# A change to a kernel

A Trainium2 kernel in Tile. Each change is traced through the code before it is run; then its result is given, and at the end why.

## The inputs

From the reference program:

~~~python
kernel_name = 'mk_cond_resid_d2_seqx_r4_1578d0'
~~~

The reference program's inputs, by name, type and shape:

~~~text
x: float32 [8, 256, 1024]
condB_coeff: float32 [8]
itok_B_0_23: int32 [8]
mask_Bx4096x4096_ik1: int32 [8, 1024, 1024]
L0_cond_W: float32 [1024, 1024]
L0_cond_b: float32 [1024]
L1_cond_W: float32 [1024, 1024]
L1_cond_b: float32 [1024]
L1_cond_lora_As: float32 [32, 1024, 16]
L1_cond_lora_Bs: float32 [32, 16, 1024]
~~~

## The kernel

This version passes the check below.

~~~python
from contextlib import ExitStack, nullcontext
from itertools import chain, islice
import concourse.bass as bass
import concourse.tile as tile
from concourse import mybir
from concourse._compat import with_exitstack
from concourse.masks import make_identity
F32 = mybir.dt.float32
I32 = mybir.dt.int32
AF = mybir.ActivationFunctionType
ALU = mybir.AluOpType
P = 128
OH = 512
CG = 2
OQ = 256
BY_HALF = 3
SEVEN = (3, 4, 5, 6, 7)
SCALING = 2.0
@with_exitstack
def kernel_body(
    ctx: ExitStack,
    tc: tile.TileContext,
    xT: bass.AP,
    coeff: bass.AP,
    itok: bass.AP,
    mask: bass.AP,
    w0T: bass.AP,
    b0: bass.AP,
    w1T: bass.AP,
    b1: bass.AP,
    lora_a: bass.AP,
    lora_b: bass.AP,
    outT: bass.AP,
):
    nc = tc.nc
    B, NG, _, _, T = xT.shape
    R = lora_b.shape[1]
    SLOTS = lora_b.shape[0]
    D = lora_b.shape[2]
    NC = D // P
    TPH = OH // P
    GB = 4
    NGROUP = B // GB
    S = 32
    const = ctx.enter_context(tc.tile_pool(name="const", bufs=1))
    mpool = ctx.enter_context(tc.tile_pool(name="mask", bufs=3))
    wpool = ctx.enter_context(tc.tile_pool(name="weff", bufs=3))
    xpool = ctx.enter_context(tc.tile_pool(name="x", bufs=2))
    ypool = ctx.enter_context(tc.tile_pool(name="y", bufs=1))
    tpool = ctx.enter_context(tc.tile_pool(name="T", bufs=6))
    spool = ctx.enter_context(tc.tile_pool(name="t", bufs=8))
    lpool = ctx.enter_context(tc.tile_pool(name="leaf", bufs=7))
    qpool = ctx.enter_context(tc.tile_pool(name="q", bufs=10))
    bpool = ctx.enter_context(tc.tile_pool(name="lb", bufs=1))
    dram = ctx.enter_context(tc.tile_pool(name="dram", bufs=1, space=bass.MemoryType.DRAM))
    psum = ctx.enter_context(tc.tile_pool(name="ps", bufs=8, space=bass.MemoryType.PSUM))
    c_row = const.tile([1, B], F32, tag="c_row", name="c_row")
    nc.scalar.dma_start(c_row, coeff)
    one_row = const.tile([1, P], F32, tag="one_row", name="one_row")
    nc.vector.memset(one_row, 1.0)
    h_sb = const.tile([P, T], F32, tag="h", name="h_sb")
    nc.vector.memset(h_sb, 0.0)
    idle_ps = psum.tile([P, T], F32, tag="ps", name="idle_ps")
    def idle(n: int):
        for _ in range(n):
            nc.tensor.matmul(idle_ps, lhsT=h_sb[:, :P], rhs=h_sb, start=True, stop=True)
    idle(1)
    c_ps = psum.tile([P, B], F32, tag="ps", name="c_ps")
    spread = nc.tensor.matmul(c_ps, lhsT=one_row, rhs=c_row, start=True, stop=True)
    with tc.issue_after(spread.ins):
        idle(3)
    two_c = const.tile([P, B], F32, tag="two_c", name="two_c")
    nc.vector.tensor_scalar_mul(two_c, c_ps, 2.0)
    neg_c = const.tile([P, B], F32, tag="neg_c", name="neg_c")
    nc.vector.tensor_scalar_mul(neg_c, c_ps, -1.0)
    itok_sb = const.tile([1, B], I32, tag="itok", name="itok_sb")
    b0_sb = const.tile([P, NC], F32, tag="b0", name="b0_sb")
    lb_pad = const.tile([P, D], F32, tag="lb", name="lb_pad")
    ones = const.tile([1, T], F32, tag="ones", name="ones")
    nc.gpsimd.memset(ones, 1.0)
    def begin_adapters(late):
        nc.vector.tensor_copy(lb_pad[:, :1], late)
        nc.vector.tensor_copy(h_sb[:, :1], late)
        nc.gpsimd.memset(lb_pad, 0.0)
        nc.gpsimd.memset(h_sb, 0.0)
        for i in range(GB):
            one = slice(i * S + R, i * S + R + 1)
            nc.gpsimd.dma_start(lb_pad[one, :], b1)
            nc.gpsimd.dma_start(h_sb[one, :], ones)
    ident = const.tile([P, P], F32, tag="ident", name="ident")
    make_identity(nc, ident)
    x_sb, m_sb, weff, raw, weff_at = {}, {}, {}, {}, {}
    anchors = {}
    w0_sb = const.tile([P, NC, D], F32, tag="w0", name="w0_sb")
    by_half = [(h, g) for h in range(2) for g in range(NG)]
    by_seven = [(0, 0), (0, 1), (0, 2), (0, 3), (1, 2), (1, 0), (1, 3), (1, 1)]
    pieces = [(0, None, c) for c in range(NC)]
    pieces += [(b, h, g) for b in range(1, B) for h, g in (by_seven if b in SEVEN else by_half)]
    def pair(name):
        return qpool.tile([P, 2, CG, OQ], F32, tag="q", name=name)
    def parts(k: int):
        return [slice(i, i + 1) for i in range(2)] if k < BY_HALF else [slice(0, 2)]
    def part(a, i: int):
        flat = a.rearrange("p i f -> (p i f)")
        return flat.rearrange("(i p f) -> i p f", i=2, p=P)[i]
    def w0_of(k: int):
        b, h, g = pieces[k]
        if b == 0:
            return w0_sb[:, g, :].rearrange("p (h o) -> p h o", h=2)
        return w0_sb[:, g * CG : (g + 1) * CG, h * OH : (h + 1) * OH]
    W1_ORDER = [
        (2 * i + u, 2 * j + v)
        for i, j in ((0, 0), (0, 1), (1, 1), (1, 0))
        for u in range(2)
        for v in range(2)
    ]
    def load(k: int):
        b, h, g = pieces[k]
        m_sb[k] = mpool.tile([P, 2, OH], I32, tag="m", name=f"m_{k}")
        last = (k + 1) % (GB * 2 * NG) == 0
        pairs = [(m_sb[k], mask[b, g if b == 0 else h * NG + g])]
        if b == 0:
            pairs.append((w0_of(k), w0T[g]))
        x_pair = g // CG if b == 0 and g % CG == 0 else g if h == 0 else None
        if x_pair is not None:
            x = x_sb[b, x_pair] = xpool.tile([P, CG, T], F32, tag=f"x{x_pair}", name=f"x_{b}_{x_pair}")
        if k < BY_HALF:
            for i in range(2):
                for t, a in pairs:
                    nc.sync.dma_start(t[:, i], part(a, i))
                if k == 0 and i == 0:
                    nc.scalar.dma_start(x[:, 0], part(xT[0, 0], 0))
                elif k == 0:
                    nc.sync.dma_start(x[:, 1], part(xT[0, 0], 1))
                elif x_pair is not None and i == 0:
                    nc.sync.dma_start(x, xT[b, x_pair])
        else:
            for t, a in pairs:
                sent = nc.sync.dma_start(t, a)
            if last:
                anchors["masks"] = sent
            if x_pair is not None:
                nc.sync.dma_start(x, xT[b, x_pair])
        if k == NG:
            nc.sync.dma_start(b0_sb, b0)
        if k == 2 * NG:
            nc.sync.dma_start(itok_sb, itok)
        for n, (q, r) in enumerate(W1_ORDER):
            if k == 0 and r % 2 == 0:
                two = pair(f"w1_{q}_{r // 2}")
                raw[q, r], raw[q, r + 1] = two[:, 0], two[:, 1]
            if k == 2 * NG + n // 2:
                nc.sync.dma_start(raw[q, r], w1T[q, r])
    def build(k: int):
        b, h, g = pieces[k]
        if k == 2 * NG:
            for c in range(NC):
                d = w0_sb[:, c, c * P : (c + 1) * P]
                with tc.issue_after(weff_at[k - 1].ins):
                    nc.vector.tensor_add(d, d, ident)
        if b not in SEVEN or (h == 0 and g < 3):
            pool, tag = wpool, "w"
        elif g >= NG // 2 or b < GB:
            pool, tag = tpool, "T"
        else:
            pool, tag = qpool, "q"
        w = pool.tile([P, CG, OH], F32, tag=tag, name=f"w_{k}")
        m = m_sb.pop(k)
        for i in parts(k):
            nc.scalar.activation(
                w[:, i], m[:, i], AF.Identity, bias=neg_c[:, b : b + 1], scale=two_c[:, b : b + 1]
            )
            weff_at[k] = nc.vector.tensor_add(w[:, i], w[:, i], w0_of(k)[:, i])
            anchors["weights"] = weff_at[k]
        weff[k] = w
    LOADS_AHEAD = 4
    BUILDS_AHEAD = 2
    n_pieces = len(pieces)
    def bank(name):
        return psum.tile([P, 2, T], F32, tag="ps", name=name)
    def first_layer(b: int, h: int, y, beside):
        ps = [bank(f"ps1_{b}_{h}_{i}") for i in range(TPH // 2)]
        for g in range(NG):
            k = (b * 2 + h) * NG + g
            if k + LOADS_AHEAD < n_pieces:
                load(k + LOADS_AHEAD)
            if k + BUILDS_AHEAD < n_pieces and pieces[k + BUILDS_AHEAD][0] not in SEVEN:
                build(k + BUILDS_AHEAD)
            w = weff.pop(k)
            for c in range(CG):
                for j in range(TPH):
                    first = g == 0 and c == 0
                    nc.tensor.matmul(
                        ps[j // 2][:, j % 2, :],
                        lhsT=w[:, c, j * P : (j + 1) * P],
                        rhs=x_sb[b, g][:, c, :],
                        start=first and j % 2 == 0,
                        stop=g == NG - 1 and c == CG - 1,
                        skip_group_check=True,
                    )
            beside(k)
        for j in range(TPH):
            ot = h * TPH + j
            nc.scalar.activation(
                y[:, j, :], ps[j // 2][:, j % 2, :], AF.Identity, bias=b0_sb[:, ot : ot + 1]
            )
    def first_batch(y, beside):
        ps = [bank(f"ps1_0_{i}") for i in range(NC // 2)]
        for c in range(NC):
            load(c + LOADS_AHEAD)
            build(c + BUILDS_AHEAD)
            w = weff.pop(c)
            for ot in range(NC):
                h, j = divmod(ot, TPH)
                nc.tensor.matmul(
                    ps[ot // 2][:, ot % 2, :],
                    lhsT=w[:, h, j * P : (j + 1) * P],
                    rhs=x_sb[0, c // CG][:, c % CG, :],
                    start=c == 0 and ot % 2 == 0,
                    stop=c == NC - 1,
                    skip_group_check=True,
                )
            beside(c)
        with tc.issue_after(weff_at[NC - 1 + BUILDS_AHEAD].ins):
            for ot in range(NC):
                h, j = divmod(ot, TPH)
                nc.vector.scalar_tensor_tensor(
                    y[h][:, j, :],
                    ps[ot // 2][:, ot % 2, :],
                    b0_sb[:, ot : ot + 1],
                    x_sb[0, ot // CG][:, ot % CG, :],
                    ALU.add,
                    ALU.add,
                )
    H = T // 2
    class Seven:
        def __init__(self, b: int):
            self.b = b
            self.w, self.t = {}, {}
            self.ps = {}
        def block(self, i, j, a):
            k = self.b * 2 * NG + pieces[self.b * 2 * NG : (self.b + 1) * 2 * NG].index(
                (self.b, i, 2 * j + a)
            )
            if k + LOADS_AHEAD < n_pieces:
                with behind("leaves"):
                    load(k + LOADS_AHEAD)
            build(k)
            self.w[f"a{i + 1}{j + 1}", a] = weff.pop(k)
        def weight_sum(self, n, op, x, y, a):
            if self.b < GB and n in ("s3", "s4"):
                s = self.w[x, a]
            elif self.b < GB and n == "s1" and a == 0:
                s = tpool.tile([P, CG, OH], F32, tag="T", name=f"{n}_{self.b}_{a}")
            else:
                s = qpool.tile([P, CG, OH], F32, tag="q", name=f"{n}_{self.b}_{a}")
            self.w[n, a] = s
            anchors["weights"] = op(s, self.w[x, a], self.w[y, a])
        def tokens(self, c, v):
            return x_sb[self.b, c][:, :, v * H : (v + 1) * H]
        def token_sum(self, n):
            t = self.t[n] = lpool.tile([P, TPH, H], F32, tag="l", name=f"{n}_{self.b}")
            for a in range(2):
                o = t[:, 2 * a : 2 * a + 2, :]
                x, y = {
                    "t1": lambda: (self.tokens(a, 1), self.tokens(a, 0)),
                    "t2": lambda: (self.tokens(2 + a, 1), self.t["t1"][:, 2 * a : 2 * a + 2, :]),
                    "t3": lambda: (self.tokens(2 + a, 1), self.tokens(a, 1)),
                    "t4": lambda: (self.tokens(2 + a, 0), self.t["t2"][:, 2 * a : 2 * a + 2, :]),
                }[n]()
                with behind("weights") if self.b < GB else nullcontext():
                    nc.vector.tensor_sub(o, x, y)
        def operands(self):
            add, sub = nc.vector.tensor_add, nc.vector.tensor_sub
            for j in range(2):
                for a in range(2):
                    self.block(0, j, a)
                    yield
            self.token_sum("t1")
            yield
            self.token_sum("t2")
            yield
            for a in range(2):
                self.block(1, 1, a)
                yield
                self.block(1, 0, a)
                yield
                self.weight_sum("s1", add, "a21", "a22", a)
                yield
                self.weight_sum("s2", sub, "s1", "a11", a)
                yield
            self.token_sum("t3")
            yield
            for a in range(2):
                self.weight_sum("s3", sub, "a11", "a21", a)
                yield
            for a in range(2):
                self.weight_sum("s4", sub, "a12", "s2", a)
                yield
            self.token_sum("t4")
            yield
        STEPS = 20
        def half(self, dest, left, right, a, first=False):
            if first and a == 0:
                self.ps[dest] = psum.tile([P, TPH, H], F32, tag="ps", name=f"{dest}7_{self.b}")
            ps, w = self.ps[dest], self.w[left, a]
            for c in range(CG):
                if isinstance(right, str):
                    r = self.t[right][:, 2 * a + c, :]
                else:
                    r = self.tokens(2 * right[0] + a, right[1])[:, c, :]
                for j in range(TPH):
                    anchors["products"] = nc.tensor.matmul(
                        ps[:, j, :],
                        lhsT=w[:, c, j * P : (j + 1) * P],
                        rhs=r,
                        start=first and a == 0 and c == 0 and j == 0,
                        stop=False,
                        skip_group_check=True,
                    )
        def out(self, i, v):
            return self.y[i][:, :, v * H : (v + 1) * H]
        def with_bias(self, i, v, ps):
            for j in range(TPH):
                ot = i * TPH + j
                nc.scalar.activation(
                    self.out(i, v)[:, j, :], ps[:, j, :], AF.Identity, bias=b0_sb[:, ot : ot + 1]
                )
        def add(self, i, v, ps):
            anchors["weights"] = nc.vector.tensor_add(self.out(i, v), ps, self.out(i, v))
        def products(self):
            ps = self.ps
            for a in range(2):
                self.half("X", "a11", (0, 0), a, first=True)
                yield
            self.with_bias(0, 0, ps["X"])
            for a in range(2):
                self.half("Y", "a12", (1, 0), a, first=True)
                yield
            with behind("weights") if self.b < GB else nullcontext():
                self.add(0, 0, ps["Y"])
            for a in range(2):
                self.half("X", "s2", "t2", a)
                yield
            self.with_bias(0, 1, ps["X"])
            for a in range(2):
                self.half("Z", "s1", "t1", a, first=True)
                yield
            self.with_bias(1, 1, ps["Z"])
            for a in range(2):
                self.half("X", "s3", "t3", a)
                yield
            self.add(1, 1, ps["X"])
            for a in range(2):
                self.half("Z", "s4", (1, 1), a)
                yield
            self.add(0, 1, ps["Z"])
            for a in range(2):
                self.half("X", "a22", "t4", a)
                yield
            self.with_bias(1, 0, ps["X"])
        HALVES = 14
    OPERANDS_AHEAD = 10
    FREE_OPERANDS = 7
    def behind(what: str):
        return tc.issue_after(anchors[what].ins) if what in anchors else nullcontext()
    class Sevens:
        def __init__(self, batches):
            self.batches = [Seven(b) for b in batches]
            self.operands = (None for batch in self.batches for _ in batch.operands())
            self.made = 0
        def begin(self, early: int):
            while self.made < early:
                with behind("layer"):
                    next(self.operands, None)
                self.made += 1
        def run(self, y, between):
            for i, batch in enumerate(self.batches):
                batch.y = y[batch.b % GB]
                between(batch.b)
                self.run_one(i, batch)
        def run_one(self, i, batch):
            products = batch.products()
            for n in range(Seven.HALVES):
                want = i * Seven.STEPS + n * Seven.STEPS // Seven.HALVES + OPERANDS_AHEAD
                while self.made < want:
                    with behind("turn") if self.made >= FREE_OPERANDS else nullcontext():
                        next(self.operands, None)
                    self.made += 1
                next(products)
            for _ in products:
                pass
    leaf_at = {}
    def keep(outer, inner, t):
        leaf_at[outer, inner] = dram.tile(
            [P, CG, OQ], F32, tag=f"{outer}{inner}", name=f"leaf_{outer}_{inner}"
        )
        nc.gpsimd.dma_start(leaf_at[outer, inner], t)
    later = []
    def combine_weights():
        quads = {
            f"A{i + 1}{j + 1}": {
                (u, v): raw[2 * i + u, 2 * j + v] for u in range(2) for v in range(2)
            }
            for i in range(2)
            for j in range(2)
        }
        def add_identity(blocks):
            for u in range(2):
                for c in range(CG):
                    d = blocks[u, u][:, c, c * P : (c + 1) * P]
                    nc.vector.tensor_add(d, d, ident)
                    yield
        def inner(name, blocks, own, place=None):
            a11, a12, a21, a22 = (blocks[u, v] for u in range(2) for v in range(2))
            s = {}
            for n in ("s1", "s2", "s3", "s4"):
                if place is None:
                    s[n] = lpool.tile([P, CG, OQ], F32, tag="l", name=f"{name}_{n}")
                else:
                    if n in ("s1", "s3"):
                        two = place(f"{name}_{n}")
                    s[n] = two[:, n in ("s2", "s4")]
                if n == "s1":
                    nc.vector.tensor_add(s[n], a21, a22)
                elif n == "s2":
                    nc.vector.tensor_sub(s[n], s["s1"], a11)
                elif n == "s3":
                    nc.vector.tensor_sub(s[n], a11, a21)
                else:
                    nc.vector.tensor_sub(s[n], a12, s["s2"])
                keep(name, n, s[n])
                yield
            for n, t in (("a11", a11), ("a12", a12), ("a22", a22)):
                if n in own:
                    keep(name, n, t)
        def two(name):
            return tpool.tile([P, 2, CG, OQ], F32, tag="T", name=name)
        def outer(name, op, x, y, out=None):
            if out is None:
                tiles = [two(f"{name}_{u}") for u in range(2)]
                out = {(u, v): tiles[u][:, v] for u in range(2) for v in range(2)}
            for uv in out:
                op(out[uv], x[uv], y[uv])
                yield
            quads[name] = out
        for i, j, name in ((0, 0, "A11"), (0, 1, "A12"), (1, 1, "A22")):
            for n, (u, v) in (("a11", (0, 0)), ("a12", (0, 1)), ("a22", (1, 1))):
                leaf_at[name, n] = w1T[2 * i + u, 2 * j + v]
        every = ("a11", "a12", "a22")
        yield from add_identity(quads["A11"])
        yield from inner("A11", quads["A11"], ("a11", "a22"))
        yield from inner("A12", quads["A12"], ())
        yield from add_identity(quads["A22"])
        yield from inner("A22", quads["A22"], ("a11", "a22"))
        yield from outer("S1", nc.vector.tensor_add, quads["A21"], quads["A22"])
        yield from inner("S1", quads["S1"], every)
        yield from outer("S2", nc.vector.tensor_sub, quads["S1"], quads["A11"])
        yield from inner("S2", quads["S2"], every)
        yield from outer("S4", nc.vector.tensor_sub, quads["A12"], quads["S2"], quads["A12"])
        def rest():
            yield from outer("S3", nc.vector.tensor_sub, quads["A11"], quads["A21"], quads["A21"])
            yield from inner("S4", quads["S4"], every, two)
            yield from inner("S3", quads["S3"], every, two)
        later.append(rest())
    la_of = {}
    def load_adapters(group: int, late):
        a = bpool.tile([P, GB, NC, R], F32, tag="la", name=f"la_{group}")
        nc.vector.tensor_copy(a[:, :, 0, 0], late.to_broadcast([P, GB]))
        if group:
            for i in range(GB):
                rows = slice(i * S, i * S + R)
                nc.vector.tensor_copy(lb_pad[rows, :1], late[rows])
        for i in range(GB):
            b = GB * group + i
            slot = nc.gpsimd.value_load(itok_sb[0:1, b : b + 1], min_val=0, max_val=SLOTS - 1)
            nc.gpsimd.dma_start(
                a[:, i].rearrange("p c r -> p (c r)"),
                lora_a[bass.ds(slot, 1)].rearrange("s p f -> (s p) f"),
            )
            nc.gpsimd.dma_start(
                lb_pad[i * S : i * S + R, :],
                lora_b[bass.ds(slot, 1)].rearrange("s r o -> (s r) o"),
            )
        la_of[group] = a
    class Right:
        def __init__(self, name, tiles):
            self.name = name
            self.b = {(u, v): tiles[v][:, 2 * u : 2 * u + 2, :] for u in range(2) for v in range(2)}
            self.t = {}
        def sums(self):
            b, t = self.b, self.t
            for n in ("t1", "t2", "t3", "t4"):
                t[n] = spool.tile([P, CG, T], F32, tag="t", name=f"{self.name}_{n}")
                if n == "t1":
                    nc.vector.tensor_sub(t[n], b[0, 1], b[0, 0])
                elif n == "t2":
                    nc.vector.tensor_sub(t[n], b[1, 1], t["t1"])
                elif n == "t3":
                    nc.vector.tensor_sub(t[n], b[1, 1], b[0, 1])
                else:
                    nc.vector.tensor_sub(t[n], b[1, 0], t["t2"])
                yield
    def second_layer(group: int, y, first, first_steps, second):
        a = la_of[group]
        halves = [[[y[2 * j + v][i] for v in range(2)] for j in range(2)] for i in range(2)]
        (b11, b12), (b21, b22) = halves
        left_leaf, right = {}, {}
        def load_leaves(name):
            for n in ("a11", "s1", "s2", "a12", "s3", "a22", "s4"):
                t = lpool.tile([P, CG, OQ], F32, tag="l", name=f"l{group}_{name}_{n}")
                anchors["leaves"] = nc.sync.dma_start(t, leaf_at[name, n])
                left_leaf[name, n] = t
        def big(name, x, y):
            tiles = []
            for v in range(2):
                t = tpool.tile([P, TPH, T], F32, tag="T", name=f"{name}_{group}_{v}")
                with behind("layer"):
                    nc.vector.tensor_sub(t, x[v], y[v])
                tiles.append(t)
            return tiles
        def product(ps, l, r, first=False, by_tile=False):
            order = [(c, j) for c in range(CG) for j in range(2)]
            if by_tile:
                order.sort(key=lambda cj: cj[1])
            with behind("products") if first else nullcontext():
                for c, j in order:
                    nc.tensor.matmul(
                        ps[:, j, :],
                        lhsT=l[:, c, j * P : (j + 1) * P],
                        rhs=r[:, c, :],
                        start=first and c == 0 and j == 0,
                        stop=False,
                        skip_group_check=True,
                    )
        def up(i, u, dest):
            ps = [bank(f"G{b}_{group}_{i}{u}") for b in range(GB)]
            for j in range(2):
                o = (2 * i + u) * OQ + j * P
                for b in range(GB):
                    rows = slice(b * S, (b + 1) * S)
                    nc.tensor.matmul(
                        ps[b][:, j, :],
                        lhsT=lb_pad[rows, o : o + P],
                        rhs=h_sb[rows, :],
                        start=j == 0,
                        stop=j == 1,
                        skip_group_check=True,
                    )
            for b in range(GB):
                nc.scalar.copy(dest[b // 2][u, b % 2], ps[b])
        def down():
            ph = bank(f"psh_{group}")
            for c in range(NC):
                for i in range(GB):
                    nc.tensor.matmul(
                        ph[i * S : i * S + R, 0, :],
                        lhsT=a[:, i, c, :],
                        rhs=y[i][c // TPH][:, c % TPH, :],
                        start=(c == 0),
                        stop=(c == NC - 1),
                    )
            for i in range(GB):
                rows = slice(i * S, i * S + R)
                nc.scalar.mul(h_sb[rows, :], ph[rows, 0, :], SCALING)
        banks = {}
        def begin(n, name, r):
            banks[n] = bank(f"X_{group}_{n}")
            product(banks[n], left_leaf[name, "a11"], r.b[0, 0], first=True)
        def read(out, ps, other=None):
            if other is None:
                return nc.scalar.copy(out, ps)
            own["reads"] = anchors["reads"] = nc.vector.tensor_add(out, ps, other)
            return anchors["reads"]
        def store(o, i, j, u, v, c=slice(0, CG), queue=nc.scalar):
            queue.dma_start(outT[GB * group + 2 * j + v, 2 * i + u][:, c], o)
        UV = [(0, 0), (0, 1), (1, 1), (1, 0)]
        def run(n, name, r, seed, out, dest=None, beside=None, early=None, mid=None, late=None, then=None):
            leaf = {k: left_leaf.pop((name, k)) for k in ("a11", "s1", "s2", "a12", "s3", "a22", "s4")}
            other = seed or {uv: None for uv in UV}
            beside = beside or iter(())
            X = banks.pop(n)
            def done(uv):
                if dest:
                    store(out[uv], *dest, *uv)
                if then:
                    then(uv)
            read(out[0, 0], X, other[0, 0])
            Z = bank(f"Z_{group}_{n}")
            product(Z, leaf["s1"], r.t["t1"], first=True)
            if early:
                early()
            product(X, leaf["s2"], r.t["t2"])
            next(beside, None)
            read(out[0, 1], X, other[0, 1])
            Y = bank(f"Y_{group}_{n}")
            product(Y, leaf["a12"], r.b[1, 0], first=True)
            read(out[0, 0], Y, out[0, 0])
            done((0, 0))
            if mid:
                mid()
            if n + 1 == len(plan):
                finish(X, Z, leaf, r, other, out, dest, beside, done)
                return
            product(X, leaf["s3"], r.t["t3"])
            next(beside, None)
            read(out[1, 1], X, other[1, 1])
            read(out[1, 1], Z, out[1, 1])
            done((1, 1))
            load_leaves(plan[n + 1])
            begin(n + 1, plan[n + 1], right[plan[n + 1]])
            next(beside, None)
            product(X, leaf["a22"], r.t["t4"])
            read(out[1, 0], X, other[1, 0])
            done((1, 0))
            next(beside, None)
            if late:
                late()
            product(Z, leaf["s4"], r.b[1, 1])
            read(out[0, 1], Z, out[0, 1])
            done((0, 1))
            for _ in beside:
                pass
        def finish(X, Z, leaf, r, other, out, dest, beside, done):
            read(out[1, 1], Z, other[1, 1])
            product(X, leaf["s3"], r.t["t3"])
            next(beside, None)
            anchors["turn"] = read(out[1, 1], X, out[1, 1])
            done((1, 1))
            product(Z, leaf["s4"], r.b[1, 1])
            for _ in beside:
                pass
            read(out[0, 1], Z, out[0, 1])
            done((0, 1))
            product(X, leaf["a22"], r.t["t4"], by_tile=True)
            for c in range(CG):
                read(out[1, 0][:, c], X[:, c], other[1, 0][:, c])
                store(out[1, 0][:, c], *dest, 1, 0, c, (nc.sync, nc.scalar)[c])
        def quads(name):
            two = [pair(f"{name}{u}_{group}") for u in range(2)]
            return {(u, v): two[u][:, v] for u, v in UV}
        def add(o, x):
            nc.vector.tensor_add(o, o, x)
        plan = ["A11", "A12", "S1", "S2", "S4", "S3", "A22"]
        right.update({"A11": first, "A12": second, "S4": Right(f"b22_{group}", b22)})
        big_t = {}
        def outer_sum(n, x, y, left):
            big_t[n] = big(f"T{n}", x, y)
            right[left] = Right(f"T{n}_{group}", big_t[n])
            yield
            yield
            yield from right[left].sums()
        def inner_sums(left):
            yield from right[left].sums()
        def ordered(steps):
            while True:
                with behind("reads" if "reads" in own else "layer"):
                    if next(steps, True):
                        return
                yield
        own = {}
        rest = ordered(chain(*later)) if group == 0 else iter(())
        with behind("masks"):
            load_leaves("A11")
        begin(0, "A11", first)
        for _ in ordered(first_steps):
            pass
        e1, c11, c12 = quads("e1"), quads("c11"), quads("c12")
        lower = (c11, c12)
        run(
            0, "A11", first, None, e1,
            beside=chain(ordered(second.sums()), outer_sum(1, b12, b11, "S1"), islice(rest, 4)),
            early=down,
            mid=lambda: up(0, 0, lower),
            late=lambda: up(0, 1, lower),
            then=lambda uv: add(c11[0, 0], e1[0, 0]) if uv == (1, 1) else None,
        )
        for uv in UV[1:]:
            add(c11[uv], e1[uv])
        run(
            1, "A12", second, c11, c11,
            dest=(0, 0),
            beside=chain(outer_sum(2, b22, big_t[1], "S2"), islice(rest, 4)),
        )
        e5 = quads("e5")
        run(
            2, "S1", right["S1"], None, e5,
            beside=chain(inner_sums("S4"), rest),
            then=lambda uv: add(c12[uv], e5[uv]),
        )
        run(
            3, "S2", right["S2"], e1, e1,
            beside=outer_sum(3, b22, b12, "S3"),
            then=lambda uv: add(c12[uv], e1[uv]),
        )
        c21, c22 = quads("c21"), quads("c22")
        upper = (c21, c22)
        run(
            4, "S4", right["S4"], c12, c12,
            dest=(0, 1),
            beside=outer_sum(4, b21, big_t[2], "A22"),
            mid=lambda: up(1, 0, upper),
            late=lambda: up(1, 1, upper),
        )
        def add_e5():
            for uv in UV:
                with behind("reads"):
                    add(c22[uv], e5[uv])
                yield
        run(5, "S3", right["S3"], e1, e1, beside=add_e5(), then=lambda uv: add(c21[uv], e1[uv]))
        def last_quarter():
            for u, v in UV:
                add(c22[u, v], e1[u, v])
                store(c22[u, v], 1, 1, u, v)
                yield
        run(6, "A22", right["A22"], c21, c21, dest=(1, 0), beside=last_quarter())
    for k in range(LOADS_AHEAD):
        load(k)
    warm = const.tile([1, 1], F32, tag="warm", name="warm")
    nc.scalar.activation(warm, one_row[:, :1], AF.Identity)
    for k in range(BUILDS_AHEAD):
        build(k)
    sums = iter(())
    def step(k: int):
        nonlocal sums
        if k == 2 * NG + 1:
            sums = combine_weights()
        with tc.issue_after(weff_at[min(k + BUILDS_AHEAD, max(weff_at))].ins):
            for _ in range(3):
                next(sums, None)
        if k >= 6 * NG - 2:
            sevens[0].begin(2 * (k - 6 * NG) + 5)
    sevens = {g: Sevens([b for b in SEVEN if b // GB == g]) for g in range(NGROUP)}
    for group in range(NGROUP):
        y = [
            [
                ypool.tile([P, TPH, T], F32, tag=f"y{i}{h}", name=f"y_{GB * group + i}_{h}")
                for h in range(2)
            ]
            for i in range(GB)
        ]
        first = Right(f"b11_{group}", [y[0][0], y[1][0]])
        second = Right(f"b21_{group}", [y[0][1], y[1][1]])
        first_steps = first.sums()
        def between(b):
            if b % GB == 2 and group:
                load_adapters(group, y[1][0][:, 0, :1])
            if b % GB == 3:
                next(first_steps)
                next(first_steps)
        if group == 0:
            first_batch(y[0], step)
            for b, h in ((1, 0), (1, 1), (2, 0), (2, 1)):
                first_layer(b, h, y[b][h], step)
            for _ in sums:
                pass
            late = y[2][1][:, 0, :1]
            begin_adapters(late)
            load_adapters(group, late)
        sevens[group].run(y, between)
        anchors["layer"] = anchors["weights"]
        if group + 1 < NGROUP:
            sevens[group + 1].begin(3)
        second_layer(group, y, first, first_steps, second)
def kernel(
    x,
    condB_coeff,
    itok_B_0_23,
    mask_Bx4096x4096_ik1,
    L0_cond_W,
    L0_cond_b,
    L1_cond_W,
    L1_cond_b,
    L1_cond_lora_As,
    L1_cond_lora_Bs,
):
    import concourse.bacc as bacc
    import numpy as np
    from concourse.bass_utils import run_bass_kernel_spmd
    def laid(a):
        return np.ascontiguousarray(a)
    x = np.asarray(x)
    B, T, D = x.shape
    NG = D // (CG * P)
    def pieces(a):
        lead = a.shape[:-2]
        n = len(lead)
        a = a.reshape(*lead, NG, CG, P, D // OH, OH)
        a = a.transpose(*range(n), n + 3, n, n + 2, n + 1, n + 4)
        return laid(a).reshape(*lead, -1, P, CG, OH)
    As = np.asarray(L1_cond_lora_As)
    slots, _, R = As.shape
    arrays = {
        "xT": laid(x.transpose(0, 2, 1).reshape(B, NG, CG, P, T).transpose(0, 1, 3, 2, 4)),
        "coeff": laid(np.asarray(condB_coeff).reshape(1, B)),
        "itok": laid(np.asarray(itok_B_0_23).reshape(1, B)),
        "mask": pieces(np.asarray(mask_Bx4096x4096_ik1)),
        "w0T": laid(np.asarray(L0_cond_W).T.reshape(D // P, P, 2, OH)),
        "b0": laid(np.asarray(L0_cond_b).reshape(D // P, P).T),
        "w1T": laid(
            np.asarray(L1_cond_W).reshape(NG, OQ, NG, CG, P).transpose(0, 2, 4, 3, 1)
        ),
        "b1": laid(np.asarray(L1_cond_b).reshape(1, D)),
        "lora_a": laid(
            As.reshape(slots, D // P, P, R).transpose(0, 2, 1, 3).reshape(slots, P, (D // P) * R)
        ),
        "lora_b": laid(np.asarray(L1_cond_lora_Bs)),
    }
    def by_part(a):
        a[:] = np.moveaxis(a, 1, 0).reshape(a.shape)
    arrays["mask"][0] = np.asarray(mask_Bx4096x4096_ik1)[0].reshape(D // P, P, 2, OH)
    for k in range(BY_HALF):
        by_part(arrays["mask"][0, k])
        by_part(arrays["w0T"][k])
    by_part(arrays["xT"][0, 0])
    nc = bacc.Bacc("TRN2", target_bir_lowering=False, num_devices=1)
    args = [
        nc.dram_tensor(name, a.shape, mybir.dt.from_np(a.dtype), kind="ExternalInput").ap()
        for name, a in arrays.items()
    ]
    outT = nc.dram_tensor("outT", (B, NG, P, CG, T), F32, kind="ExternalOutput").ap()
    with tile.TileContext(nc) as tc:
        kernel_body(tc, *args, outT)
    r = run_bass_kernel_spmd(nc, [arrays], core_ids=[0])
    outT = np.asarray(r.results[0]["outT"]).transpose(0, 1, 3, 2, 4).reshape(B, D, T)
    return laid(outT.transpose(0, 2, 1))
~~~

## The check

Each version is built for the chip and then run in the instruction-level simulator with its race detector on. The run must end, and the outputs must be finite and agree with the reference within bounds. A version can fail by a data race, a semaphore race, a deadlock, NaN or inf, wrong values, a read of memory that it has not written, or a refusal by the build. The simulator fills memory that was never written with NaN and refuses most reads of bytes that still belong to an earlier tile. Tile gives a tile its slot at its first write; tiles of one tag take their slots in the order in which the code first writes them, while other ready work may be reordered; a deadlock over slots is found when the kernel is built. The race detector takes semaphore waits and drains, with what follows from them, as order. Queue order serves between TensorE's matmuls and transposes, except in the row-tile case below; on another engine it does not order a compute instruction's write after an earlier compute instruction's read, whatever the distance. It also counts as data races, when nothing orders them, two engines on one PSUM bank and 32-partition quadrant, reads included; two matmuls from different row tiles of one tiling mode into one bank and quadrant; and two Pool instructions in which different Q7 cores both read or both write the same 16 partitions, the cores being counted from each operand's start partition. A wait on an engine's compute instruction covers its earlier compute instructions. Most reads of SBUF or PSUM bytes last written under another tensor's name are refused, padding included.

## Change 1, to the kernel above

~~~diff
--- before.py
+++ after.py
@@ -43,8 +43,7 @@
     NGROUP = B // GB
     S = 32
     const = ctx.enter_context(tc.tile_pool(name="const", bufs=1))
-    mpool = ctx.enter_context(tc.tile_pool(name="mask", bufs=3))
-    wpool = ctx.enter_context(tc.tile_pool(name="weff", bufs=3))
+    wpool = ctx.enter_context(tc.tile_pool(name="weff", bufs=6))
     xpool = ctx.enter_context(tc.tile_pool(name="x", bufs=2))
     ypool = ctx.enter_context(tc.tile_pool(name="y", bufs=1))
     tpool = ctx.enter_context(tc.tile_pool(name="T", bufs=6))
@@ -89,7 +88,7 @@
             nc.gpsimd.dma_start(h_sb[one, :], ones)
     ident = const.tile([P, P], F32, tag="ident", name="ident")
     make_identity(nc, ident)
-    x_sb, m_sb, weff, raw, weff_at = {}, {}, {}, {}, {}
+    x_sb, weff, raw, weff_at = {}, {}, {}, {}
     anchors = {}
     w0_sb = const.tile([P, NC, D], F32, tag="w0", name="w0_sb")
     by_half = [(h, g) for h in range(2) for g in range(NG)]
@@ -116,9 +115,15 @@
     ]
     def load(k: int):
         b, h, g = pieces[k]
-        m_sb[k] = mpool.tile([P, 2, OH], I32, tag="m", name=f"m_{k}")
+        if b in SEVEN and k % (2 * NG) >= 6:
+            pool, tag = qpool, "q"
+        elif b in SEVEN and b % 2:
+            pool, tag = tpool, "T"
+        else:
+            pool, tag = wpool, "w"
+        weff[k] = pool.tile([P, CG, OH], F32, tag=tag, name=f"w_{k}")
         last = (k + 1) % (GB * 2 * NG) == 0
-        pairs = [(m_sb[k], mask[b, g if b == 0 else h * NG + g])]
+        pairs = [(weff[k].bitcast(I32), mask[b, g if b == 0 else h * NG + g])]
         if b == 0:
             pairs.append((w0_of(k), w0T[g]))
         x_pair = g // CG if b == 0 and g % CG == 0 else g if h == 0 else None
@@ -158,21 +163,20 @@
                 d = w0_sb[:, c, c * P : (c + 1) * P]
                 with tc.issue_after(weff_at[k - 1].ins):
                     nc.vector.tensor_add(d, d, ident)
-        if b not in SEVEN or (h == 0 and g < 3):
-            pool, tag = wpool, "w"
-        elif g >= NG // 2 or b < GB:
-            pool, tag = tpool, "T"
-        else:
-            pool, tag = qpool, "q"
-        w = pool.tile([P, CG, OH], F32, tag=tag, name=f"w_{k}")
-        m = m_sb.pop(k)
+        w = weff[k]
+        m = w.bitcast(I32)
         for i in parts(k):
             nc.scalar.activation(
                 w[:, i], m[:, i], AF.Identity, bias=neg_c[:, b : b + 1], scale=two_c[:, b : b + 1]
             )
             weff_at[k] = nc.vector.tensor_add(w[:, i], w[:, i], w0_of(k)[:, i])
             anchors["weights"] = weff_at[k]
-        weff[k] = w
+    loaded = 0
+    def load_to(n: int):
+        nonlocal loaded
+        while loaded < min(n, n_pieces):
+            load(loaded)
+            loaded += 1
     LOADS_AHEAD = 4
     BUILDS_AHEAD = 2
     n_pieces = len(pieces)
@@ -182,8 +186,8 @@
         ps = [bank(f"ps1_{b}_{h}_{i}") for i in range(TPH // 2)]
         for g in range(NG):
             k = (b * 2 + h) * NG + g
-            if k + LOADS_AHEAD < n_pieces:
-                load(k + LOADS_AHEAD)
+            n = k + LOADS_AHEAD + 1
+            load_to(min(n + max(0, n - (GB - 1) * 2 * NG), GB * 2 * NG))
             if k + BUILDS_AHEAD < n_pieces and pieces[k + BUILDS_AHEAD][0] not in SEVEN:
                 build(k + BUILDS_AHEAD)
             w = weff.pop(k)
@@ -207,7 +211,7 @@
     def first_batch(y, beside):
         ps = [bank(f"ps1_0_{i}") for i in range(NC // 2)]
         for c in range(NC):
-            load(c + LOADS_AHEAD)
+            load_to(c + LOADS_AHEAD + 1)
             build(c + BUILDS_AHEAD)
             w = weff.pop(c)
             for ot in range(NC):
@@ -233,25 +237,25 @@
                     ALU.add,
                 )
     H = T // 2
+    SEVEN_AHEAD = 6
+    limit = GB * 2 * NG
     class Seven:
         def __init__(self, b: int):
             self.b = b
             self.w, self.t = {}, {}
             self.ps = {}
+            self.mid = lambda: None
         def block(self, i, j, a):
             k = self.b * 2 * NG + pieces[self.b * 2 * NG : (self.b + 1) * 2 * NG].index(
                 (self.b, i, 2 * j + a)
             )
-            if k + LOADS_AHEAD < n_pieces:
-                with behind("leaves"):
-                    load(k + LOADS_AHEAD)
+            with behind("leaves"):
+                load_to(min(k + SEVEN_AHEAD, limit))
             build(k)
             self.w[f"a{i + 1}{j + 1}", a] = weff.pop(k)
         def weight_sum(self, n, op, x, y, a):
             if self.b < GB and n in ("s3", "s4"):
                 s = self.w[x, a]
-            elif self.b < GB and n == "s1" and a == 0:
-                s = tpool.tile([P, CG, OH], F32, tag="T", name=f"{n}_{self.b}_{a}")
             else:
                 s = qpool.tile([P, CG, OH], F32, tag="q", name=f"{n}_{self.b}_{a}")
             self.w[n, a] = s
@@ -347,6 +351,7 @@
                 self.half("Z", "s1", "t1", a, first=True)
                 yield
             self.with_bias(1, 1, ps["Z"])
+            self.mid()
             for a in range(2):
                 self.half("X", "s3", "t3", a)
                 yield
@@ -396,7 +401,7 @@
             [P, CG, OQ], F32, tag=f"{outer}{inner}", name=f"leaf_{outer}_{inner}"
         )
         nc.gpsimd.dma_start(leaf_at[outer, inner], t)
-    later = []
+    later = {}
     def combine_weights():
         quads = {
             f"A{i + 1}{j + 1}": {
@@ -411,16 +416,11 @@
                     d = blocks[u, u][:, c, c * P : (c + 1) * P]
                     nc.vector.tensor_add(d, d, ident)
                     yield
-        def inner(name, blocks, own, place=None):
+        def inner(name, blocks, own):
             a11, a12, a21, a22 = (blocks[u, v] for u in range(2) for v in range(2))
             s = {}
             for n in ("s1", "s2", "s3", "s4"):
-                if place is None:
-                    s[n] = lpool.tile([P, CG, OQ], F32, tag="l", name=f"{name}_{n}")
-                else:
-                    if n in ("s1", "s3"):
-                        two = place(f"{name}_{n}")
-                    s[n] = two[:, n in ("s2", "s4")]
+                s[n] = lpool.tile([P, CG, OQ], F32, tag="l", name=f"{name}_{n}")
                 if n == "s1":
                     nc.vector.tensor_add(s[n], a21, a22)
                 elif n == "s2":
@@ -434,16 +434,33 @@
             for n, t in (("a11", a11), ("a12", a12), ("a22", a22)):
                 if n in own:
                     keep(name, n, t)
+        def inner_in_place(name, blocks, own):
+            a11, a12, a21, a22 = (blocks[u, v] for u in range(2) for v in range(2))
+            for n, t in (("a11", a11), ("a12", a12), ("a22", a22)):
+                if n in own:
+                    keep(name, n, t)
+            yield
+            for n, op, o, x, y in (
+                ("s1", nc.vector.tensor_add, a22, a21, a22),
+                ("s3", nc.vector.tensor_sub, a21, a11, a21),
+                ("s2", nc.vector.tensor_sub, a11, a22, a11),
+                ("s4", nc.vector.tensor_sub, a12, a12, a11),
+            ):
+                op(o, x, y)
+                keep(name, n, o)
+                yield
         def two(name):
-            return tpool.tile([P, 2, CG, OQ], F32, tag="T", name=name)
-        def outer(name, op, x, y, out=None):
-            if out is None:
-                tiles = [two(f"{name}_{u}") for u in range(2)]
-                out = {(u, v): tiles[u][:, v] for u in range(2) for v in range(2)}
+            tiles = [pair(f"{name}_{u}") for u in range(2)]
+            return {(u, v): tiles[u][:, v] for u in range(2) for v in range(2)}
+        def outer(name, op, x, y, out):
             for uv in out:
                 op(out[uv], x[uv], y[uv])
                 yield
             quads[name] = out
+        def again(i, j, out):
+            for (u, v), t in out.items():
+                at = leaf_at.get((f"A{i + 1}{j + 1}", f"a{u + 1}{v + 1}"), w1T[2 * i + u, 2 * j + v])
+                nc.gpsimd.dma_start(t, at)
         for i, j, name in ((0, 0, "A11"), (0, 1, "A12"), (1, 1, "A22")):
             for n, (u, v) in (("a11", (0, 0)), ("a12", (0, 1)), ("a22", (1, 1))):
                 leaf_at[name, n] = w1T[2 * i + u, 2 * j + v]
@@ -452,17 +469,28 @@
         yield from inner("A11", quads["A11"], ("a11", "a22"))
         yield from inner("A12", quads["A12"], ())
         yield from add_identity(quads["A22"])
-        yield from inner("A22", quads["A22"], ("a11", "a22"))
-        yield from outer("S1", nc.vector.tensor_add, quads["A21"], quads["A22"])
+        for n, uv in (("a11", (0, 0)), ("a22", (1, 1))):
+            keep("A22", n, quads["A22"][uv])
+        yield from outer("S1", nc.vector.tensor_add, quads["A21"], quads["A22"], two("S1"))
         yield from inner("S1", quads["S1"], every)
-        yield from outer("S2", nc.vector.tensor_sub, quads["S1"], quads["A11"])
-        yield from inner("S2", quads["S2"], every)
+        yield from outer("S2", nc.vector.tensor_sub, quads["S1"], quads["A11"], quads["A11"])
         yield from outer("S4", nc.vector.tensor_sub, quads["A12"], quads["S2"], quads["A12"])
-        def rest():
-            yield from outer("S3", nc.vector.tensor_sub, quads["A11"], quads["A21"], quads["A21"])
-            yield from inner("S4", quads["S4"], every, two)
-            yield from inner("S3", quads["S3"], every, two)
-        later.append(rest())
+        def s3():
+            a11, a21 = two("A11"), two("A21")
+            again(0, 0, a11)
+            again(1, 0, a21)
+            yield
+            yield from outer("S3", nc.vector.tensor_sub, a11, a21, a21)
+            yield from inner_in_place("S3", a21, every)
+        def a22():
+            tiles = [wpool.tile([P, 2, CG, OQ], F32, tag="w", name=f"A22_{u}") for u in range(2)]
+            out = {(u, v): tiles[u][:, v] for u in range(2) for v in range(2)}
+            again(1, 1, out)
+            yield from inner_in_place("A22", out, ())
+        later["S2"] = inner_in_place("S2", quads["S2"], every)
+        later["S4"] = inner_in_place("S4", quads["S4"], every)
+        later["S3"] = s3()
+        later["A22"] = a22()
     la_of = {}
     def load_adapters(group: int, late):
         a = bpool.tile([P, GB, NC, R], F32, tag="la", name=f"la_{group}")
@@ -659,17 +687,18 @@
                         return
                 yield
         own = {}
-        rest = ordered(chain(*later)) if group == 0 else iter(())
+        left = {n: ordered(later.get(n, iter(())) if group == 0 else iter(())) for n in plan}
         with behind("masks"):
             load_leaves("A11")
         begin(0, "A11", first)
-        for _ in ordered(first_steps):
+        for _ in chain(ordered(first_steps), left["S2"], left["A22"]):
             pass
+        t1 = outer_sum(1, b12, b11, "S1")
         e1, c11, c12 = quads("e1"), quads("c11"), quads("c12")
         lower = (c11, c12)
         run(
             0, "A11", first, None, e1,
-            beside=chain(ordered(second.sums()), outer_sum(1, b12, b11, "S1"), islice(rest, 4)),
+            beside=chain(ordered(second.sums()), left["S4"], islice(t1, 2)),
             early=down,
             mid=lambda: up(0, 0, lower),
             late=lambda: up(0, 1, lower),
@@ -677,15 +706,16 @@
         )
         for uv in UV[1:]:
             add(c11[uv], e1[uv])
+        t2 = outer_sum(2, b22, big_t[1], "S2")
         run(
             1, "A12", second, c11, c11,
             dest=(0, 0),
-            beside=chain(outer_sum(2, b22, big_t[1], "S2"), islice(rest, 4)),
+            beside=chain(t1, islice(left["S3"], 1), t2),
         )
         e5 = quads("e5")
         run(
             2, "S1", right["S1"], None, e5,
-            beside=chain(inner_sums("S4"), rest),
+            beside=chain(inner_sums("S4"), left["S3"]),
             then=lambda uv: add(c12[uv], e5[uv]),
         )
         run(
@@ -708,14 +738,16 @@
                     add(c22[uv], e5[uv])
                 yield
         run(5, "S3", right["S3"], e1, e1, beside=add_e5(), then=lambda uv: add(c21[uv], e1[uv]))
+        if group + 1 < NGROUP:
+            with behind("leaves"):
+                load_to((group + 1) * GB * 2 * NG + 6)
         def last_quarter():
             for u, v in UV:
                 add(c22[u, v], e1[u, v])
                 store(c22[u, v], 1, 1, u, v)
                 yield
         run(6, "A22", right["A22"], c21, c21, dest=(1, 0), beside=last_quarter())
-    for k in range(LOADS_AHEAD):
-        load(k)
+    load_to(LOADS_AHEAD)
     warm = const.tile([1, 1], F32, tag="warm", name="warm")
     nc.scalar.activation(warm, one_row[:, :1], AF.Identity)
     for k in range(BUILDS_AHEAD):
@@ -728,8 +760,8 @@
         with tc.issue_after(weff_at[min(k + BUILDS_AHEAD, max(weff_at))].ins):
             for _ in range(3):
                 next(sums, None)
-        if k >= 6 * NG - 2:
-            sevens[0].begin(2 * (k - 6 * NG) + 5)
+        if k >= 5 * NG:
+            sevens[0].begin((1, 2, 4, 6)[k - 5 * NG])
     sevens = {g: Sevens([b for b in SEVEN if b // GB == g]) for g in range(NGROUP)}
     for group in range(NGROUP):
         y = [
@@ -754,13 +786,19 @@
                 first_layer(b, h, y[b][h], step)
             for _ in sums:
                 pass
-            late = y[2][1][:, 0, :1]
-            begin_adapters(late)
-            load_adapters(group, late)
+            def mid(late=y[GB - 1][1][:, 0, H : H + 1]):
+                with behind("weights"):
+                    begin_adapters(late)
+                    load_adapters(0, late)
+                for n in ("S2", "A22", "S4"):
+                    next(later[n])
+            sevens[0].batches[-1].mid = mid
         sevens[group].run(y, between)
         anchors["layer"] = anchors["weights"]
         if group + 1 < NGROUP:
+            limit += 4
             sevens[group + 1].begin(3)
+            limit = n_pieces
         second_layer(group, y, first, first_steps, second)
 def kernel(
     x,
~~~

### Trace

1. Hunks in order.
- Pools: `mpool` (3 slots) goes; `wpool` grows from 3 to 6 slots.
- `load` takes the weight tile itself, from "q", "T" or "w", and sends the mask into its `bitcast(I32)`.
- `build` works in place on that tile; `load_to` keeps a running count.
- `first_layer`, `first_batch` and `Seven.block` call `load_to`, `Seven.block` under `limit` and `SEVEN_AHEAD`.
- `s1` of batch 3 for a = 0 moves from "T" to "q"; `products` calls `self.mid()`.
- `later` becomes a dict. `inner_in_place`, `again`, `s3` and `a22` are new; S2 overwrites A11.
- `second_layer`: the `left` generators, with the besides of runs 0 to 2 rearranged, and a `load_to` after run 5.
- Main loop: `begin((1,2,4,6)[...])`; adapters and three first steps move into `mid`; `limit += 4`.

2. Space. A mask tile is 2·512·4 = 4096 bytes and a weight tile is the same. Three mask slots go and three weight slots come, so the SBUF sum is unchanged. The A22 tiles `[P, 2, CG, OQ]` are also 4096 bytes.

3. Does the in-place build lose data? `activation(w[:, i], m[:, i], ...)` reads int32 and writes fp32 at the same addresses, one 4-byte element for another, and `tensor_add(w, w, w0)` follows on the Vector engine. Both go through one tile, so Tile's tracking orders DMA, ScalarE, VectorE and matmul. For k < 3 the halves use `t[:, i]`, shape [P, 512], against `part(a, i)`; the shapes match. Only the view's name under `bitcast` is unseen; a view of the same tile carries the same bytes.

4. Tag "w", six slots, code order (NG = 4, eight pieces per batch). At c = 0, pieces 0 to 4 are loaded; at c = 7, 7 to 11: five live. At k = 19, n = 24, so 19 to 23 are live. At k = 20, n = 25 gives 26, but 24 and 25 belong to batch 3, in "T". In `mid`, A22_0 and A22_1 take two with no others live. `begin(3)` with `limit` 36 loads 32 to 35, six in all. `left["A22"]` is drained before run 0, so 36 and 37, loaded after run 5, make six again. Batch 6's piece 48 is loaded at block 43, operand index 23, met at n = 10 of batch 4; only piece 36 (a22, a = 0) is then still to be read. No excess.

5. Tag "T". `begin(1)` at k = 20 runs block 24, which loads to 30: 24 to 29, six tiles, and no earlier "T" tile now exists. Their last readers are batch 3's products and sums, before `big`. Batch 5 takes 40 to 45 after `second_layer(0)`. Batch 7's 56 comes at block 51, at n = 10 of batch 5, when only piece 44 is live; 57 and 58 make four. Closed.

6. Tag "q", ten slots, the tightest. Eight raw pairs are first written in loads 8 to 15, all emitted by k = 11. S1's two pairs make ten. `combine_weights` has 4+4+4+4+4+4+4+4 = 32 yields; three per step from k = 9 finishes it at k = 19. Then only S2 (in A11) and S4 (in A12) live, four tiles. Batch 3 adds 30, 31, two `s1` and two `s2`: ten. Piece 30 arrives at k = 21, after the combine ended.

7. "q" in `second_layer(0)`. `left["S2"]` drains before run 0, leaving S4's two; e1, c11 and c12 bring eight. S4 is drained inside run 0. In run 1 `islice(left["S3"], 1)` writes A11 and A21, four more: ten. Run 2's e5 needs two; c11 is finished and stored in run 1, so e1, c12, A11, A21 and e5 make ten. S3 drains in run 2, then c21 and c22 give e1, c12, e5, c21, c22: ten. In group 1 batch 4 holds 38, 39 and eight sums, ten; 46 comes at n = 9, when 38, s3_1 and two s4 remain.

8. Tag "t", eight slots. S1's sums now run beside run 1. `outer_sum` has spent its two empty yields in run 0, so the four nexts of run 1 make t1 to t4 of S1 beside `second`'s four: at most eight. The drain then makes S2's four after `product(X, leaf["a22"], r.t["t4"])`, with S1's: eight. `big_t[1]` exists when `t2` is made, since `islice(t1, 2)` ran its first step.

9. Are sums and leaves there before use? `begin(2, "S1", right["S1"])` in run 1 finds `right["S1"]` from run 0; run 2's `begin` of S2 finds it from run 1. `load_leaves("S2")` in run 2 follows the drained `left["S2"]`; S4 is loaded in run 3, S3 in run 4, A22 in run 5, each after its keeps. The a11 and a22 of A22 are kept directly after `add_identity`; a12 stays `w1T`.

10. Arithmetic of `inner_in_place`. a22 ← a21+a22 (s1); a21 ← a11−a21 (s3); a11 ← s1−a11 (s2); a12 ← a12−s2 (s4). No source is overwritten before its last reading, and the kept copies of a11, a12 and a22 are sent in the first step; the write after that read is Tile's to order. `again(0,0)` takes the identity-bearing copies of a11 and a22 from DRAM and the others from `w1T`; A21 has no DRAM entry and falls to `w1T[2+u, v]`, which is right. S2 = S1−A11 into A11, then S4 = A12−S2: correct.

11. In-place `s3` of batch 3 overwrites a11: operand 15 is made at n = 5, after the a11 products at n = 0 and 1; `s4` comes from n = 6, after a12's at 2 and 3.

12. `mid`. `late` is column H of `y[3][1]`; `with_bias(1, 1)` writes columns H to T just before. Its shape [P, 1] serves the same copies. The keys of `later` exist, as the combine has ended. The new DMAs on Pool touch only SBUF and DRAM. The adapters are loaded before `down` and `up`.

13. Tag "x", two slots. x of batch 3 is loaded at k = 20 beside batch 2's; x of batch 4 after batch 3's; 40 brings batch 5's beside batch 4's. Never three live. Tag "l" has fewer tiles than before, in program order, and PSUM is not touched.

14. Do the `issue_after` edges make a cycle? "weights", "leaves", "reads" and "layer" all point at instructions already traced, so with live counts within the slots the program order itself is a feasible schedule.

15. Weighing. The riskiest new access is the S3 reload into "q" in run 1, exactly ten live; the drain `for _ in beside: pass` of run 0, which frees S4, closes it. What remains is the unseen behaviour of `bitcast` on a tile. The forecast is a pass.

Verdict before the run: it passes the check (chance of passing: 83 in 100).

### Result

The version passed the check.

## Why change 1 passed

A near version deadlocked:

~~~text
DeadlockException: Deadlock detected!
Tile A22_1_843 (needed by I-846, InstDMACopy from kernel.py::463) is waiting for a slot of tag 'w' of pool 'weff' (bufs=6); all of that tag's slots are held by A22_0_842, w_32_630, w_33_658, w_34_664, w_35_683, w_36_697.
Tile e50_0_1210 (needed by I-1212, InstTensorCopy from kernel.py::600) is waiting for a slot of tag 'q' of pool 'q' (bufs=10); all of that tag's slots are held by A11_0_1186, A11_1_1187, A21_0_1188, A21_1_1189, c120_0_971, c121_0_972, e10_0_967, e11_0_968, w_38_912, w_39_916.
[cut]
~~~

From that version to this one:

~~~diff
--- before.py
+++ after.py
@@ -239,5 +239,5 @@
     H = T // 2
     SEVEN_AHEAD = 6
-    limit = n_pieces
+    limit = GB * 2 * NG
     class Seven:
         def __init__(self, b: int):
@@ -797,5 +797,5 @@
         anchors["layer"] = anchors["weights"]
         if group + 1 < NGROUP:
-            limit = loaded + 4
+            limit += 4
             sevens[group + 1].begin(3)
             limit = n_pieces
~~~

The place most easily broken is the prefetch across the group boundary, because the A22 tiles now share tag "w" with masks loaded early, and S3's reload shares "q" with them. Code and message together give the rule: a tile keeps its slot until its last reader, so a prefetched weight of batch 4 holds one through `second_layer(0)`.

Here `limit = GB * 2 * NG` is 32, so batch 3's blocks load nothing beyond piece 31. `mid` then writes A22_0 and A22_1 with no earlier piece left alive in "w". `limit += 4` gives 36, so `begin(3)` adds only 32 to 35: six. Pieces 36 and 37 come after run 5, once A22 is drained. Pieces 38 and 39 stay out of "q", so A11, A21, e1, c12 and e5 make exactly ten.

The near version had `limit = n_pieces`. Block 31 called `load_to(37)`, which left w_32 to w_36 loaded; with A22_0 that fills six, and A22_1 waits, as printed. Its `limit = loaded + 4` was then 41, so blocks 32 to 34 loaded 37 to 39, one each. w_38 and w_39 joined the eight tiles of A11, A21, c12 and e1, and e5 waited. With the first line changed, `loaded + 4` would also be 36, so that line is the decisive one (the mixed version was not run).

On a chip. No chip run of this version is shown, and a pass in the simulator leaves that open.

The trace in hindsight. The forecast was right. Steps 4 and 7 decided it: four prefetched pieces plus two A22 tiles in "w", and ten tiles in "q" at e5; the near version's message shows both counts overrun by earlier loads. The recount gives 32 yields ending at k = 19, `s3` at n = 5, and piece 48 at n = 10 of batch 4, all as written. Step 3 rested on the unseen handling of `bitcast` on a tile; the pass settles that for the build and the simulator.

To carry over. When a change lets prefetched tiles share a tag with other tiles, count the slots at the boundary between phases, using the furthest index the load limit lets the earlier phase reach.
